# A change to a kernel

A Trainium2 kernel in Tile for eight cores. Each change is traced through the code before it is run; then its result is given, and at the end why.

## The inputs

From the reference program:

~~~python
kernel_name = 'mk_conv_preact_d2_conv_nchw64_d5a6e7'
~~~

The reference program's inputs, by name, type and shape, before any split over the cores:

~~~text
x: bfloat16 [8, 64, 256, 256]
L0_conv_w_LL: bfloat16 [64, 64]
L0_conv_b_LL: bfloat16 [64]
L0_conv_w_LH: bfloat16 [64, 64]
L0_conv_b_LH: bfloat16 [64]
L0_conv_w_HL: bfloat16 [64, 64]
L0_conv_b_HL: bfloat16 [64]
L0_conv_w_HH: bfloat16 [64, 64]
L0_conv_b_HH: bfloat16 [64]
L1_conv_weights1: bfloat16 [64, 64, 32, 32]
L1_conv_weights2: bfloat16 [64, 64, 32, 32]
~~~

## The kernel

This version passes the check below.

~~~python
import math
import ml_dtypes
import numpy as np
from concourse import bass, mybir
from concourse.libnrt import ArmIdentity
from concourse.kernels.custom_comms.operand import get_peer_info
_CORES = ("core_a", "core_b", "hbm")
_RANK_ARM = {a.logical: a for a in (ArmIdentity(k, n=128) for k in range(128))}
BF = mybir.dt.bfloat16
F32 = mybir.dt.float32
ALU = mybir.AluOpType
ACT = mybir.ActivationFunctionType
NB = 8
XR = 6
def input_shard_spec():
    return {
        "x": (None, None, _CORES, None),
        "L1_conv_weights1": (None, None, None, _CORES),
        "L1_conv_weights2": (None, None, None, _CORES),
    }
def _tables():
    n = np.arange(256)
    end = (n == 0) | (n == 255)
    eps_n = np.where(end, 1.0, 2.0)
    low = np.arange(32)
    kk = np.concatenate([low, 224 + low])
    eps_k = np.where((kk == 0) | (kk == 255), 1.0, 2.0)
    cos_l = np.cos(np.pi * n[:, None] * low[None, :] / 255.0)
    cos_k = np.cos(np.pi * n[:, None] * kk[None, :] / 255.0)
    dwf = eps_n[:, None] * cos_l
    dw = np.stack([dwf, dwf[n ^ 1]], 1).reshape(2, 128, 64).transpose(1, 0, 2)
    b01 = np.stack([dwf[0::2].sum(0), dwf[1::2].sum(0)])
    b3 = np.concatenate([-b01.sum(0, keepdims=True), b01]).reshape(3, 8, 4).transpose(0, 2, 1)
    b3 = np.repeat(b3[:, :, :, None], 16, 3).reshape(3, 512).astype(np.float32)
    dh = (eps_n[:, None] * cos_k).reshape(128, 2, 64)
    ck = (cos_k * eps_k[None, :]).T.reshape(2, 2, 16, 128, 2).transpose(1, 0, 2, 4, 3)
    cl = (cos_l * np.where(low == 0, 1.0, 2.0)[None, :]).T
    bf = ml_dtypes.bfloat16
    sgn = np.array([1.0, -1.0])
    mix = np.zeros((2, 64, 2, 2, 2, 64), np.float32)
    bc = np.zeros((4, 2, 3), np.float32)
    for s2 in range(2):
        for a in range(2):
            for eh in range(2):
                for ew in range(2):
                    mix[s2, :, a, eh, ew, :] = 0.25 * sgn[s2 * eh] * sgn[a * ew] * np.eye(64)
                    bc[2 * a + s2, eh, 1 + ew] = 0.5 * sgn[s2 * eh] * sgn[a * ew]
    w1 = np.zeros((128, 774), np.float32)
    w1[:, 0:512] = mix.reshape(128, 512)
    w1[:, 512:640] = np.eye(128)
    w1[:4, 640:646] = bc.reshape(4, 6)
    w2 = np.zeros((128, 640), np.float32)
    w1[:, 646:774] = dw.reshape(128, 128)
    w2[:, 0:128] = dh.reshape(128, 128)
    w2[:64, 128:384] = ck.reshape(64, 256)
    w2[:32, 384:640] = cl
    f = np.zeros((128, 132), np.float32)
    p = np.arange(128)
    f[:, 0:128] = ((p[:, None] % 64) // 2 == (p[None, :] % 64) // 2)
    for q in range(128):
        if q % 32 < 16:
            f[q, 128 + q % 2] = 1.0 / 32.0
            f[q, 130 + q % 2] = 1.0 / (32.0 * 4096.0)
    dc = np.zeros((8, 128, 1), np.float32)
    dc[0, :64, 0] = 510.0 * 510.0
    return w1.astype(bf), w2.astype(bf), f, dc, b3
def kernel(tc, ins, outs):
    nc = tc.nc
    out = outs[0]
    x = ins["x"]
    pid = nc.partition_id()
    t_w1, t_w2, t_f, t_dc, t_b3 = _tables()
    d_w1 = nc.inline_tensor(t_w1, name="tab_w1")
    d_w2 = nc.inline_tensor(t_w2, name="tab_w2")
    d_f = nc.inline_tensor(t_f, name="tab_f")
    d_b3 = nc.inline_tensor(t_b3, name="tab_b3")
    d_dc = nc.inline_tensor(t_dc, name="tab_dc")
    with (
        tc.tile_pool(name="cst", bufs=1) as cst,
        tc.tile_pool(name="wk", bufs=2) as wk,
        tc.tile_pool(name="one", bufs=1) as one,
        tc.tile_pool(name="pb", bufs=2, space=bass.MemoryType.PSUM) as pb,
        tc.tile_pool(name="ps", bufs=2, space=bass.MemoryType.PSUM) as ps,
    ):
        w1t = cst.tile([128, 774], BF, name="w1t")
        w2t = cst.tile([128, 640], BF, name="w2t")
        fc = cst.tile([128, 132], F32, name="fc")
        dcm = cst.tile([128, 1], F32, name="dcm")
        wl1 = cst.tile([128, 64, 128], BF, name="wl1")
        wm = cst.tile([128, 2, 128], F32, name="wm")
        wsum = cst.tile([128, 128], F32, name="wsum")
        bconst = cst.tile([128, 2], F32, name="bconst")
        wn = cst.tile([128, 2, 64], BF, name="wn")
        eps_t = cst.tile([128, 1], F32, name="eps_t")
        b4 = cst.tile([4, 64], BF, name="b4")
        csrc = cst.tile([1, 64], BF, name="csrc")
        cdst = cst.tile([8, NB, 64], BF, name="cdst")
        xb = [cst.tile([128, 16, 256], BF, name=f"xb{i}") for i in range(XR)]
        slots_d = cst.tile([128, 3, 4096], BF, name="slots_d")
        slots_x = [cst.tile([128, 4, 4096], BF, name=f"slots_x{i}") for i in range(2)]
        sg = [cst.tile([128, 2, 128], F32, name=f"sg{i}") for i in range(2)]
        yr = [cst.tile([128, 4, 2, 64], BF, name=f"yr{i}") for i in range(4)]
        b3 = cst.tile([3, 512], F32, name="b3")
        bc3 = cst.tile([3, 128], F32, name="bc3")
        mr3 = [cst.tile([128, 3], F32, name=f"mr3{i}") for i in range(2)]
        gall = [cst.tile([128, 16, 2, 64], BF, name=f"gall{i}") for i in range(3)]
        tz = [cst.tile([128, 64, 2, 2], BF, name=f"tz{i}") for i in range(2)]
        acc = [cst.tile([128, 2, 8], F32, name=f"acc{i}") for i in range(2)]
        mix = w1t[:, 0:512].rearrange("p (a e f) -> p a e f", a=2, e=2)
        idb = w1t[:, 512:640]
        bcf = w1t[0:4, 640:646].rearrange("p (h d) -> p h d", h=2)
        dw = w1t[:, 646:774].rearrange("p (c l) -> p c l", c=2)
        dh = w2t[:, 0:128].rearrange("p (d k) -> p d k", d=2)
        ck = w2t[0:64, 128:384].rearrange("p (d u) -> p d u", d=2)
        cl = w2t[:, 384:640]
        gm = fc[:, 0:128]
        wmode = wl1
        def load_x(b, n=1):
            t = xb[b % XR]
            s = 16 // n
            for j in range(n):
                for d in range(2):
                    nc.sync.dma_start(
                        out=t[64 * d : 64 * d + 64, s * j : s * j + s],
                        in_=x[b].rearrange("c (u d) w -> d c u w", d=2)[d][:, s * j : s * j + s],
                    )
        nc.gpsimd.memset(eps_t[:], 1e-5)
        warm = cst.tile([128, 1], F32, name="warm")
        nc.scalar.activation(out=warm[:], in_=eps_t[:], func=ACT.Sqrt)
        load_x(0, 2)
        for s, nm in enumerate("LL LH HL HH".split()):
            nc.gpsimd.dma_start(out=wn[64 * (s % 2) : 64 * (s % 2) + 64, s // 2], in_=ins["L0_conv_w_" + nm][:, :])
            nc.gpsimd.dma_start(out=b4[s : s + 1, :], in_=ins["L0_conv_b_" + nm][:].rearrange("(p o) -> p o", p=1))
        nc.gpsimd.dma_start(out=dcm[:], in_=d_dc[bass.ds(pid, 1), :, :].rearrange("r p o -> p (r o)"))
        nc.sync.dma_start(out=fc[:], in_=d_f[:, :])
        nc.sync.dma_start(out=w1t[:], in_=d_w1[:, :])
        nc.sync.dma_start(out=b3[:], in_=d_b3[:, :])
        load_x(1, 2)
        nc.sync.dma_start(out=w2t[:], in_=d_w2[:, :])
        def behind(ap):
            nc.sync.keepalive_nop([nc.sync.lower_ap(ap)])
        raw = [xb[XR - 2], xb[XR - 1]]
        prev = w2t[:]
        for o in range(2):
            for h, nm in enumerate(("L1_conv_weights1", "L1_conv_weights2")):
                behind(prev)
                prev = raw[o][64 * h : 64 * h + 64]
                nc.sync.dma_start(out=prev, in_=ins[nm][:, 32 * o : 32 * o + 32].rearrange("i o k l -> i o (k l)"))
        for b in range(2, XR - 2):
            for d in range(2):
                behind(prev)
                prev = xb[b][64 * d : 64 * d + 64]
                nc.sync.dma_start(out=prev, in_=x[b].rearrange("c (u d) w -> d c u w", d=2)[d])
        for i in range(2):
            nc.gpsimd.memset(tz[i][:], 0.0)
            nc.gpsimd.memset(acc[i][:], 0.0)
            nc.gpsimd.memset(mr3[i][:], 0.0)
        nc.gpsimd.memset(csrc[:], 0.0)
        for i in range(3):
            nc.vector.memset(gall[i][:], 0.0)
        recv = [t[:] for t in (slots_d, *slots_x, *sg, *yr, *gall, cdst)]
        with (
            tc.collective(replica_groups=[list(range(8))], shared_outs=recv, sems=10 * NB) as cc,
            tc.manual_schedule(engines={mybir.EngineType.PE, mybir.EngineType.DVE, mybir.EngineType.Activation, mybir.EngineType.Pool, mybir.EngineType.SP}),
        ):
            e1, e2, ey, e3, ec, ls, pd0, pd1, px0, px1 = (cc.sems[i * NB : (i + 1) * NB] for i in range(10))
            flight = []
            def stats_send(st, b, which, sem):
                pst = ps.tile([128, 512], F32, name="sm")
                nc.tensor.matmul(pst[0:2, 0:128], lhsT=st[:], rhs=gm, start=True, stop=True)
                so = wk.tile([2, 128], F32, name=f"so{which}")
                nc.vector.tensor_copy(out=so[:], in_=pst[0:2, 0:128])
                q = 32 * (b % 4)
                dst = sg[which][q : q + 16, b // 4, :]
                n = cc.remote_dma_broadcast_einops(dst, so[:], remote_sem=sem, repeat="R p f -> S (R p) f")
                cc.wait_inc(sem, n, acquire=[dst])
            def stats_recv(b, which):
                q = 32 * (b % 4)
                pst = ps.tile([128, 512], F32, name="sm")
                sel = fc[q : q + 16, 128 + 2 * which : 130 + 2 * which]
                nc.tensor.matmul(pst[:, 0:2], lhsT=sg[which][q : q + 16, b // 4, :], rhs=sel, start=True, stop=True)
                ms = wk.tile([128, 2], F32, name=f"ms{which}")
                nc.vector.tensor_copy(out=ms[:], in_=pst[:, 0:2])
                r = wk.tile([128, 1], F32, name=f"r{which}")
                nc.vector.scalar_tensor_tensor(out=r[:], in0=ms[:, 0:1], scalar=ms[:, 0:1], in1=ms[:, 1:2], op0=ALU.mult, op1=ALU.subtract)
                nc.vector.tensor_scalar(out=r[:], in0=r[:], scalar1=0.0, scalar2=None, op0=ALU.min)
                nc.scalar.activation(out=r[:], in_=r[:], func=ACT.Sqrt, bias=eps_t[:], scale=-1.0)
                nc.vector.reciprocal(out=r[:], in_=r[:])
                return ms, r
            def spectrum(b):
                t = xb[b % XR]
                sp = spec[b] = wk.tile([128, 2, 4, 8, 16], BF, name="spec", bufs=3)
                for uh in range(2):
                    xts = []
                    for wc in range(2):
                        xt = one.tile([128, 8, 128], BF, name="xt", bufs=4)
                        xts.append(xt)
                        pt = pb.tile([128, 8, 128], BF, name="pt")
                        for u in range(8):
                            nc.tensor.transpose(pt[:, u], t[:, 8 * uh + u, 128 * wc : 128 * wc + 128], idb)
                        if (uh, wc) == (0, 1):
                            nc.vector.tensor_copy(out=xt[:], in_=pt[:])
                        else:
                            nc.scalar.copy(out=xt[:], in_=pt[:])
                        yield ((0.55, 0, 0.9, 0, 0.55), (0.55, 1.13, 0, 0, 2.0), (0.55, 0, 0.9, 0, 0.55), (0.55, 0, 0.9, 0, 2.0))[2 * uh + wc]
                    pd_ = ps.tile([128, 512], F32, name="sm")
                    pv = pd_[:].rearrange("p (u f) -> p u f", u=8)
                    for u in range(8):
                        for wc in range(2):
                            nc.tensor.matmul(pv[:, u], lhsT=xts[wc][:, u, :], rhs=dw[:, wc], start=wc == 0, stop=wc == 1)
                    for i in range(2):
                        nc.scalar.copy(
                            out=sp[:, i, :, :, 8 * uh : 8 * uh + 8],
                            in_=pd_[:].rearrange("p (u t s j) -> p t j s u", u=8, t=2, s=8)[:, i])
                    if uh == 0:
                        yield (0.7, 0, 0.7, 0, 0.7)
                done_sp[b] = True
                yield (0.7, 0, 0.7, 0)
            def s1(b):
                t = xb[b % XR]
                st6 = wk.tile([128, 8, 6], F32, name="st6")
                for i in range(8):
                    nc.vector.bn_stats(out=st6[:, i, :], in_=t[:, 2 * i : 2 * i + 2, :].rearrange("p u w -> p (u w)"))
                    yield (0, 0.6, 0, 0) if i < 7 else (0.4, 0.7, 0, 0.1)
                st = wk.tile([128, 2], F32, name="st1")
                nc.vector.bn_aggr(out=st[:], in_=st6[:].rearrange("p a b -> p (a b)"))
                nc.vector.scalar_tensor_tensor(out=st[:, 1:2], in0=st[:, 0:1], scalar=st[:, 0:1], in1=st[:, 1:2], op0=ALU.mult, op1=ALU.add)
                stats_send(st, b, 0, e1[b])
            def prep_weights():
                pst = ps.tile([128, 512], F32, name="sm")
                pw = pst[:, 0:256].rearrange("p (e h o) -> p e h o", e=2, h=2)
                for dy in range(2):
                    for eh in range(2):
                        for a in range(2):
                            nc.tensor.matmul(pw[64 * dy : 64 * dy + 64, :, eh ^ dy, :], lhsT=wn[:, a, :], rhs=mix[:, a, eh, :], start=a == 0, stop=a == 1)
                for h in range(2):
                    nc.tensor.matmul(pst[64 * h : 64 * h + 64, 256:258], lhsT=b4[:], rhs=bcf[:, h, 1:3], start=True, stop=True)
                    nc.tensor.matmul(pst[0:3, 384 + 64 * h : 448 + 64 * h], lhsT=bcf[:, h, :], rhs=b4[:], start=True, stop=True)
                nc.scalar.copy(out=wm[:].rearrange("p a b -> p (a b)"), in_=pst[:, 0:256])
                nc.scalar.copy(out=bconst[:], in_=pst[:, 256:258])
                nc.scalar.copy(out=bc3[:], in_=pst[0:3, 384:512])
                nc.gpsimd.tensor_tensor(out=wsum[:], in0=wm[:, 0], in1=wm[:, 1], op=ALU.add)
            def s2(b):
                t = xb[b % XR]
                ms, r = stats_recv(b, 0)
                a = wk.tile([128, 2, 128], BF, name="a")
                nc.vector.tensor_scalar(out=a[:], in0=wm[:], scalar1=r[:], scalar2=None, op0=ALU.mult)
                mr = mr3[b % 2]
                nc.vector.tensor_tensor(out=mr[:, 0:1], in0=ms[:, 0:1], in1=r[:], op=ALU.mult)
                pst = ps.tile([128, 512], F32, name="sm")
                nc.tensor.matmul(pst[:, 0:1], lhsT=wsum[:], rhs=mr[:, 0:1], start=True, stop=True)
                nc.tensor.matmul(pst[0:3, 128:256], lhsT=mr[:], rhs=wsum[:], start=True, stop=True)
                mwr = wk.tile([128, 1], F32, name="mwr")
                nc.vector.tensor_copy(out=mwr[:], in_=pst[:, 0:1])
                bias = wk.tile([128, 2], F32, name="bias")
                nc.vector.tensor_scalar(out=bias[:], in0=bconst[:], scalar1=mwr[:], scalar2=None, op0=ALU.subtract)
                row = wk.tile([3, 128], F32, name="row")
                nc.vector.tensor_tensor(out=row[:], in0=pst[0:3, 128:256], in1=bc3[:], op=ALU.add)
                ac = acc[b % 2]
                def group(g):
                    xv = t[:, 4 * g : 4 * g + 4, :].rearrange("p u (v d) -> p d u v", d=2)
                    big = pb.tile([128, 2, 512], F32, name="big")
                    for dx in range(2):
                        for k in range(2):
                            nc.tensor.matmul(big[:, dx], lhsT=a[:, dx ^ k, :], rhs=xv[:, k], start=k == 0, stop=(k == 1 and dx == 0))
                        if dx:
                            nc.tensor.matmul(big[:, dx], lhsT=idb, rhs=xv[:, dx], start=False, stop=True)
                    for dx in range(2):
                        src = big[:, dx].rearrange("p (u v) -> p u v", u=4)
                        ao = ac[:, 0, 2 * g + dx : 2 * g + dx + 1]
                        if dx:
                            nc.scalar.activation(out=xv[:, dx], in_=src, func=ACT.Identity, bias=bias[:, dx : dx + 1], scale=1.0, accum_out=ao)
                        else:
                            nc.vector.scalar_tensor_tensor(out=xv[:, dx], in0=src, scalar=bias[:, dx : dx + 1], in1=xv[:, dx], op0=ALU.add, op1=ALU.add, accum_out=ao)
                def square(g):
                    junk = one.tile([128, 1024], BF, name="junk")
                    v = t[:, 4 * g : 4 * g + 4, :].rearrange("p u w -> p (u w)")
                    if b == 0 and g % 2:
                        nc.vector.scalar_tensor_tensor(out=junk[:], in0=v, scalar=1.0, in1=v, op0=ALU.mult, op1=ALU.mult, accum_out=ac[:, 1, g : g + 1])
                    else:
                        nc.scalar.activation(out=junk[:], in_=v, func=ACT.Square, accum_out=ac[:, 1, g : g + 1])
                sq = [(0, 1.1, 0, 0) if b == 0 and g % 2 else (0, 0, 1.05, 0) for g in range(4)]
                yield (1.4, 0.67, 0.67, 0, 1.4)
                group(0)
                yield (1.4, 0.67, 0.67, 0, 1.4)
                group(1)
                yield sq[0] + (0.1,)
                square(0)
                yield (2.0, 0.6, 0, 0.1, 2.0, lambda: done_sp[b])
                sp = spec[b]
                py = ps.tile([128, 512], F32, name="sm")
                for j in range(4):
                    o = py[:, 128 * j : 128 * j + 128]
                    z0, z1 = (sp[:, i, j].rearrange("p s u -> p (s u)") for i in range(2))
                    nc.tensor.matmul(o, lhsT=z0, rhs=a[:, 0, :], start=True, stop=False)
                    nc.tensor.matmul(o, lhsT=z1, rhs=a[:, 1, :], start=False, stop=False)
                    nc.tensor.matmul(o, lhsT=z0, rhs=idb, start=False, stop=False)
                    nc.tensor.matmul(o, lhsT=b3[:, 128 * j : 128 * j + 128], rhs=row[:], start=False, stop=True)
                ys = wk.tile([128, 512], BF, name="ys")
                nc.vector.tensor_copy(out=ys[:], in_=py[:])
                n = cc.remote_dma_broadcast_einops(
                    yr[b % 4][:].rearrange("p j d o -> p (j d o)"), ys[:], remote_sem=ey[b],
                    rearrange="R (S u) f -> S (R u) f", sizes={"S": 8, "u": 16})
                cc.wait_inc(ey[b], n, acquire=[yr[b % 4][:]])
                yield (1.4, 0.67, 0.67, 0, 1.4)
                group(2)
                yield sq[1] + (0.1,)
                square(1)
                yield (1.4, 0.67, 0.67, 0, 1.4)
                group(3)
                conv[b] = True
                yield sq[2]
                square(2)
                yield sq[3]
                square(3)
                yield (0.3, 0.4, 0, 0.1)
                st = wk.tile([128, 2], F32, name="st2")
                nc.vector.tensor_reduce(out=st[:], in_=ac[:], op=ALU.add, axis=mybir.AxisListType.X)
                stats_send(st, b, 1, e2[b])
            def s3(b):
                y = yr[b % 4]
                pst = ps.tile([128, 512], F32, name="sm")
                for l in range(4):
                    for h in range(2):
                        for d in range(2):
                            nc.tensor.matmul(
                                pst[64 * h : 64 * h + 64, 32 * l : 32 * l + 32],
                                lhsT=y[:, l, d, :], rhs=dh[:, d, 32 * h : 32 * h + 32],
                                start=d == 0, stop=d == 1)
                ms, r = stats_recv(b, 1)
                md = wk.tile([128, 1], F32, name="md")
                nc.vector.tensor_tensor(out=md[:], in0=ms[:, 0:1], in1=dcm[:], op=ALU.mult)
                z = tz[b % 2]
                zv = z[:].rearrange("p (k l) m h -> p k l m h", l=4)
                for h in range(2):
                    q = slice(64 * h, 64 * h + 64)
                    src = pst[q, 0:128].rearrange("p (l m k) -> p k l m", l=4, m=2)
                    nc.vector.tensor_scalar(out=zv[q, :, :, :, h], in0=src, scalar1=r[q], scalar2=None, op0=ALU.mult)
                nc.vector.tensor_scalar(out=z[0:64, 0, 0, 0:1], in0=pst[0:64, 0:1], scalar1=md[0:64], scalar2=r[0:64], op0=ALU.subtract, op1=ALU.mult)
                yield (1.9, 0.35, 0, 0, None, lambda: spread[0] == 16)
                pf = ps.tile([128, 512], F32, name="sm")
                for m in range(64):
                    nc.tensor.matmul(pf[:, 4 * m : 4 * m + 4], lhsT=wmode[:, m, :], rhs=z[:, m].rearrange("p m h -> p (m h)"), start=True, stop=True)
                f = wk.tile([128, 4, 4, 16], BF, name="f")
                nc.vector.tensor_copy(out=f[:], in_=pf[:, 0:256].rearrange("p (k l j) -> p l j k", k=16, l=4))
                yield (0.45, 0.35, 0.3, 0)
                ptt = pb.tile([128, 8, 128], BF, name="pt")
                for l in range(4):
                    nc.tensor.transpose(ptt[0:64, l, :], f[:, l].rearrange("p j k -> p (j k)"), idb)
                ft = wk.tile([64, 4, 64], BF, name="ft")
                tv = ptt[:, 0:4, :].rearrange("p l (o m) -> p m l o", m=2)
                nc.vector.tensor_copy(out=ft[0:32], in_=tv[0:32, 0])
                nc.scalar.copy(out=ft[32:64], in_=tv[32:64, 1])
                yield (0.45, 0.35, 0.3, 0.1, None, lambda: b < 2 or done4[b - 2] == 4)
                pg = ps.tile([128, 512], F32, name="sm")
                gs = wk.tile([128, 2, 4, 64], BF, name="gs")
                for d in range(2):
                    nc.tensor.matmul(pg[:, 256 * d : 256 * d + 256], lhsT=ck[:, d, :], rhs=ft[:].rearrange("p l o -> p (l o)"), start=True, stop=True)
                nc.scalar.copy(out=gs[:, 0].rearrange("p l o -> p (l o)"), in_=pg[:, 0:256])
                nc.vector.tensor_copy(out=gs[:, 1].rearrange("p l o -> p (l o)"), in_=pg[:, 256:512])
                ga = gall[b % 3]
                if b:
                    nc.gpsimd.keepalive_nop([nc.gpsimd.lower_ap(gall[(b - 1) % 3][0:32])])
                if b >= 2:
                    nc.gpsimd.clobber_nop([nc.gpsimd.lower_ap(gall[(b + 1) % 3][0:32])])
                n = 0
                for d in range(2):
                    n += cc.remote_dma_broadcast_einops(
                        ga[0:32, :, d, :], gs[:, d], remote_sem=e3[b],
                        rearrange="R (S u) l o -> S (R l) u o", sizes={"S": 8, "u": 16})
                cc.wait_inc(e3[b], n, acquire=[ga[0:32]])
            def s4(b):
                t = xb[b % XR]
                ga = gall[b % 3]
                for g in range(4):
                    big = pb.tile([128, 4, 256], F32, name="big")
                    for u in range(4):
                        if u >= 2:
                            nc.tensor.matmul(big[:, u, :], lhsT=idb, rhs=t[:, 4 * g + u, :], start=True, stop=False)
                        nc.tensor.matmul(big[:, u, :], lhsT=ga[:, 4 * g + u].rearrange("p d o -> p (d o)"), rhs=cl, start=u < 2, stop=True)
                    dst = t[:, 4 * g : 4 * g + 4, :]
                    nc.vector.tensor_tensor(out=dst[:, 0:2], in0=big[:, 0:2], in1=dst[:, 0:2], op=ALU.add)
                    nc.scalar.copy(out=dst[:, 2:4], in_=big[:, 2:4])
                    done4[b] += 1
                    if g < 3:
                        yield (0.9, 0.6, 0.5, 0, 0.9)
            def credit(b):
                nc.gpsimd.clobber_nop([nc.gpsimd.lower_ap(slots_d[:]), nc.gpsimd.lower_ap(slots_x[b % 2][:])])
                n = cc.remote_dma_broadcast_einops(cdst[:, b, :], csrc[:], remote_sem=ec[b], repeat="R p f -> S (R p) f")
                cc.wait_inc(ec[b], n, acquire=[cdst[:, b, :]])
                nc.gpsimd.clobber_nop([nc.gpsimd.lower_ap(cdst[:, b, :])])
            def write(b, src, r, u0, u1):
                us = 0.091 * (u1 - u0)
                for d in range(2):
                    ahead, k = 0.0, len(flight)
                    while k and ahead < 3.0:
                        k -= 1
                        ahead += flight[k][1]
                    if ahead >= 3.0 and k:
                        nc.sync.clobber_nop([nc.sync.lower_ap(flight[k - 1][0])])
                    dst = out[b].rearrange("o (r u d) w -> r d o u w", r=8, d=2)[r, d][:, u0:u1]
                    part = src[64 * d : 64 * d + 64]
                    flight.append((part, us))
                    nc.sync.dma_start(out=dst, in_=part, cond=pid == 0)
            def peer(base, r):
                return get_peer_info(_RANK_ARM[base + r].pa, _RANK_ARM[base].pa)
            def sent(b, r, base):
                cc.wait_inc(ls[b], 2 * peer(base, r).peer_dma_mask.bit_count(), acquire_for_writing=[xb[b % XR][:]], block_collective=True)
            def send(b, h):
                t = xb[b % XR]
                flat = t[:].rearrange("p u w -> p (u w)")
                sx = slots_x[b % 2]
                w = slice(2048 * h, 2048 * h + 2048)
                sd, px = (pd0, pd1)[h][b], (px0, px1)[h][b]
                for arm in tc.SwitchCoreId([mybir.EngineType.Pool], n=128):
                    r = arm.logical % 8
                    base = arm.logical - r
                    if r:
                        if h == 0 and b >= 2:
                            sent(b - 2, r, base)
                        p = peer(base, r)
                        dst, sem = (slots_d[:, r - 1, w], sd) if r < 4 else (sx[:, r - 4, w], px)
                        cc.remote_dma(dst, flat[:, w], remote_sem=sem, local_sem=ls[b], pid=p.peer_pid, routing_id=p.peer_routing_id, dma_engine_mask=p.peer_dma_mask)
                    else:
                        got = [sum(peer(base, q).peer_dma_mask.bit_count() for q in qs) for qs in (range(1, 4), range(4, 8))]
                        cc.wait_inc(sd, got[0], acquire=[slots_d[:, :, w]])
                        cc.wait_inc(px, got[1], acquire=[sx[:, :, w]])
            def writes(b):
                t = xb[b % XR]
                sx = slots_x[b % 2]
                def part(tile, i, h):
                    return tile[:, i, 2048 * h : 2048 * h + 2048].rearrange("p (u w) -> p u w", u=8)
                for h in range(2):
                    write(b, t[:, 8 * h : 8 * h + 8], 0, 8 * h, 8 * h + 8)
                for h in range(2):
                    for r in range(1, 4):
                        write(b, part(slots_d, r - 1, h), r, 8 * h, 8 * h + 8)
                    if b == 0:
                        for r in range(4, 8):
                            write(b, part(sx, r - 4, h), r, 8 * h, 8 * h + 8)
                if b:
                    for h in range(2):
                        for r in range(4, 8):
                            write(b, part(sx, r - 4, h), r, 8 * h, 8 * h + 8)
            done4 = [0] * NB
            done_sp = [False] * NB
            conv = [False] * NB
            spec = [None] * NB
            ended = [[False] * NB for _ in range(4)]
            loaded = [9.0, 12.0, 25.0, 29.0] + [None] * (NB - 4)
            out_at = [None] * NB
            clock = [0.0]
            def image(b):
                stages = (s1, s2, s3, s4)
                first = ((0, 0.6, 0, 0), (0.3, 1.0, 0.2, 0), (1.2, 1.8, 0.2, 0), (0.9, 0.6, 0.5, 0, 0.9))
                ready = (
                    lambda: loaded[b] is not None and (b == 0 or ended[0][b - 1]),
                    lambda: b == 0 or conv[b - 1],
                    lambda: b == 0 or ended[2][b - 1],
                    lambda: b == 0 or ended[3][b - 1],
                )
                for i in range(4):
                    c = first[i] + (None,) * (5 - len(first[i])) + (ready[i],)
                    yield c, (2.5 if i else 0.0), ((lambda: loaded[b]) if i == 0 else None)
                    for c in stages[i](b):
                        yield c, 0.15, None
                    ended[i][b] = True
            def prelude(b):
                yield (0.55, 0, 0.9, 0, 0.55, lambda: loaded[b] is not None and (b < 2 or conv[b - 2]) and (b == 0 or done_sp[b - 1])), 0.0, lambda: loaded[b]
                for c in spectrum(b):
                    yield c, 0.0, None
            def sender(b):
                for h in range(2):
                    def ok(h=h):
                        return done4[b] >= 2 * h + 2 and (b == 0 or out_at[b - 1] is not None)
                    yield (0, 0, 0, 0.1, None, ok), 0.5, (lambda: 0.0 if b == 0 else out_at[b - 1] + 12.0)
                    if h == 0 and b:
                        credit(b)
                    send(b, h)
                if 2 <= b and b - 2 + XR < NB:
                    load_x(b - 2 + XR)
                    loaded[b - 2 + XR] = clock[0] + 8.0
                writes(b)
                out_at[b] = max(clock[0] + 3.0, 0.0 if b == 0 else out_at[b - 1] + 23.3)
            spread = [0]
            def spreader():
                for o in range(2):
                    v = raw[o][:].rearrange("p u w -> p (u w)").rearrange("p (c q) -> p q c", q=64)
                    for i in range(8):
                        dst, src = wl1[:, 8 * i : 8 * i + 8, 64 * o : 64 * o + 64], v[:, 8 * i : 8 * i + 8]
                        on_act = i % 3 == 2
                        yield ((0, 0, 0.55, 0) if on_act else (0, 0, 0, 0.9)), 0.0, (19.0 if o == 0 and i == 0 else None)
                        if on_act:
                            nc.scalar.copy(out=dst, in_=src)
                        else:
                            nc.gpsimd.tensor_copy(out=dst, in_=src)
                        spread[0] += 1
                for b in range(XR - 2, XR):
                    load_x(b)
                    loaded[b] = clock[0] + 4.0 + 4.0 * (b - XR + 2)
            def drive(gens):
                free = [0.0] * 4
                live = []
                def step(entry, at):
                    try:
                        c, pre, floor = next(entry["g"])
                    except StopIteration:
                        live.remove(entry)
                        return
                    entry.update(c=tuple(c) + (None,) * (6 - len(c)), at=at + pre, floor=floor)
                for rank, g in gens:
                    e = {"g": g, "rank": rank}
                    live.append(e)
                    step(e, 0.0)
                while live:
                    best = None
                    for e in live:
                        c = e["c"]
                        if c[5] is not None and not c[5]():
                            continue
                        at = e["at"]
                        fl = e["floor"]
                        if fl is not None:
                            fl = fl() if callable(fl) else fl
                            at = max(at, fl)
                        lead = next((i for i in range(4) if c[i] > 0), 3)
                        at = max(at, free[lead])
                        if any(
                            o["rank"] < e["rank"] and o["floor"] is None and at < o["at"] and (o["c"][5] is None or o["c"][5]())
                            and any(c[i] > 0 and o["c"][i] > 0 and at + c[i] > o["at"] + 0.3 for i in range(4))
                            for o in live
                        ):
                            at += 0.8
                        key = (at, e["rank"])
                        if best is None or key < best[0]:
                            best = (key, e)
                    assert best is not None, "no step can run"
                    (at, _), e = best
                    c = e["c"]
                    end = at
                    for i in range(4):
                        if c[i] > 0:
                            free[i] = max(free[i], at + (0.3 if end > at else 0.0)) + c[i]
                            end = max(end, free[i])
                    clock[0] = at
                    step(e, at + c[4] if c[4] is not None else end)
            prep_weights()
            drive([(b, image(b)) for b in range(NB)] + [(b + 0.3, prelude(b)) for b in range(NB)] + [(b - 0.5, sender(b)) for b in range(NB)] + [(NB, spreader())])
            for arm in tc.SwitchCoreId([mybir.EngineType.Pool], n=128):
                r = arm.logical % 8
                if r:
                    for b in range(NB - 2, NB):
                        sent(b, r, arm.logical - r)
~~~

## The check

Each version is built for the chip and then run in the instruction-level simulator with its race detector on. The run must end, and the outputs must be finite and agree with the reference within bounds. A version can fail by a data race, a semaphore race, a deadlock, NaN or inf, wrong values, a read of memory that it has not written, or a refusal by the build. The simulator fills memory that was never written with NaN and refuses most reads of bytes that still belong to an earlier tile. Tile gives a tile its slot at its first write; tiles of one tag take their slots in the order in which the code first writes them, while other ready work may be reordered; a deadlock over slots is found when the kernel is built.

## Change 1, to the kernel above

~~~diff
--- before.py
+++ after.py
@@ -198,11 +198,11 @@
                         pt = pb.tile([128, 8, 128], BF, name="pt")
                         for u in range(8):
                             nc.tensor.transpose(pt[:, u], t[:, 8 * uh + u, 128 * wc : 128 * wc + 128], idb)
-                        if (uh, wc) == (0, 1):
+                        if wc and b:
                             nc.vector.tensor_copy(out=xt[:], in_=pt[:])
                         else:
                             nc.scalar.copy(out=xt[:], in_=pt[:])
-                        yield ((0.55, 0, 0.9, 0, 0.55), (0.55, 1.13, 0, 0, 2.0), (0.55, 0, 0.9, 0, 0.55), (0.55, 0, 0.9, 0, 2.0))[2 * uh + wc]
+                        yield
                     pd_ = ps.tile([128, 512], F32, name="sm")
                     pv = pd_[:].rearrange("p (u f) -> p u f", u=8)
                     for u in range(8):
@@ -212,20 +212,18 @@
                         nc.scalar.copy(
                             out=sp[:, i, :, :, 8 * uh : 8 * uh + 8],
                             in_=pd_[:].rearrange("p (u t s j) -> p t j s u", u=8, t=2, s=8)[:, i])
-                    if uh == 0:
-                        yield (0.7, 0, 0.7, 0, 0.7)
-                done_sp[b] = True
-                yield (0.7, 0, 0.7, 0)
+                    yield
             def s1(b):
                 t = xb[b % XR]
                 st6 = wk.tile([128, 8, 6], F32, name="st6")
                 for i in range(8):
                     nc.vector.bn_stats(out=st6[:, i, :], in_=t[:, 2 * i : 2 * i + 2, :].rearrange("p u w -> p (u w)"))
-                    yield (0, 0.6, 0, 0) if i < 7 else (0.4, 0.7, 0, 0.1)
+                    yield
                 st = wk.tile([128, 2], F32, name="st1")
                 nc.vector.bn_aggr(out=st[:], in_=st6[:].rearrange("p a b -> p (a b)"))
                 nc.vector.scalar_tensor_tensor(out=st[:, 1:2], in0=st[:, 0:1], scalar=st[:, 0:1], in1=st[:, 1:2], op0=ALU.mult, op1=ALU.add)
                 stats_send(st, b, 0, e1[b])
+                yield
             def prep_weights():
                 pst = ps.tile([128, 512], F32, name="sm")
                 pw = pst[:, 0:256].rearrange("p (e h o) -> p e h o", e=2, h=2)
@@ -243,6 +241,7 @@
             def s2(b):
                 t = xb[b % XR]
                 ms, r = stats_recv(b, 0)
+                yield
                 a = wk.tile([128, 2, 128], BF, name="a")
                 nc.vector.tensor_scalar(out=a[:], in0=wm[:], scalar1=r[:], scalar2=None, op0=ALU.mult)
                 mr = mr3[b % 2]
@@ -259,14 +258,14 @@
                 ac = acc[b % 2]
                 def group(g):
                     xv = t[:, 4 * g : 4 * g + 4, :].rearrange("p u (v d) -> p d u v", d=2)
-                    big = pb.tile([128, 2, 512], F32, name="big")
+                    bigs = [pb.tile([128, 512], F32, name="big", bufs=4) for _ in range(2)]
                     for dx in range(2):
                         for k in range(2):
-                            nc.tensor.matmul(big[:, dx], lhsT=a[:, dx ^ k, :], rhs=xv[:, k], start=k == 0, stop=(k == 1 and dx == 0))
+                            nc.tensor.matmul(bigs[dx][:], lhsT=a[:, dx ^ k, :], rhs=xv[:, k], start=k == 0, stop=(k == 1 and dx == 0))
                         if dx:
-                            nc.tensor.matmul(big[:, dx], lhsT=idb, rhs=xv[:, dx], start=False, stop=True)
+                            nc.tensor.matmul(bigs[dx][:], lhsT=idb, rhs=xv[:, dx], start=False, stop=True)
                     for dx in range(2):
-                        src = big[:, dx].rearrange("p (u v) -> p u v", u=4)
+                        src = bigs[dx][:].rearrange("p (u v) -> p u v", u=4)
                         ao = ac[:, 0, 2 * g + dx : 2 * g + dx + 1]
                         if dx:
                             nc.scalar.activation(out=xv[:, dx], in_=src, func=ACT.Identity, bias=bias[:, dx : dx + 1], scale=1.0, accum_out=ao)
@@ -279,14 +278,12 @@
                         nc.vector.scalar_tensor_tensor(out=junk[:], in0=v, scalar=1.0, in1=v, op0=ALU.mult, op1=ALU.mult, accum_out=ac[:, 1, g : g + 1])
                     else:
                         nc.scalar.activation(out=junk[:], in_=v, func=ACT.Square, accum_out=ac[:, 1, g : g + 1])
-                sq = [(0, 1.1, 0, 0) if b == 0 and g % 2 else (0, 0, 1.05, 0) for g in range(4)]
-                yield (1.4, 0.67, 0.67, 0, 1.4)
+                yield
                 group(0)
-                yield (1.4, 0.67, 0.67, 0, 1.4)
+                yield
                 group(1)
-                yield sq[0] + (0.1,)
                 square(0)
-                yield (2.0, 0.6, 0, 0.1, 2.0, lambda: done_sp[b])
+                yield
                 sp = spec[b]
                 py = ps.tile([128, 512], F32, name="sm")
                 for j in range(4):
@@ -302,23 +299,22 @@
                     yr[b % 4][:].rearrange("p j d o -> p (j d o)"), ys[:], remote_sem=ey[b],
                     rearrange="R (S u) f -> S (R u) f", sizes={"S": 8, "u": 16})
                 cc.wait_inc(ey[b], n, acquire=[yr[b % 4][:]])
-                yield (1.4, 0.67, 0.67, 0, 1.4)
+                square(1)
+                yield
                 group(2)
-                yield sq[1] + (0.1,)
-                square(1)
-                yield (1.4, 0.67, 0.67, 0, 1.4)
+                yield
                 group(3)
-                conv[b] = True
-                yield sq[2]
                 square(2)
-                yield sq[3]
+                yield
                 square(3)
-                yield (0.3, 0.4, 0, 0.1)
                 st = wk.tile([128, 2], F32, name="st2")
                 nc.vector.tensor_reduce(out=st[:], in_=ac[:], op=ALU.add, axis=mybir.AxisListType.X)
                 stats_send(st, b, 1, e2[b])
+                yield
             def s3(b):
                 y = yr[b % 4]
+                ms, r = stats_recv(b, 1)
+                yield
                 pst = ps.tile([128, 512], F32, name="sm")
                 for l in range(4):
                     for h in range(2):
@@ -327,7 +323,6 @@
                                 pst[64 * h : 64 * h + 64, 32 * l : 32 * l + 32],
                                 lhsT=y[:, l, d, :], rhs=dh[:, d, 32 * h : 32 * h + 32],
                                 start=d == 0, stop=d == 1)
-                ms, r = stats_recv(b, 1)
                 md = wk.tile([128, 1], F32, name="md")
                 nc.vector.tensor_tensor(out=md[:], in0=ms[:, 0:1], in1=dcm[:], op=ALU.mult)
                 z = tz[b % 2]
@@ -337,13 +332,13 @@
                     src = pst[q, 0:128].rearrange("p (l m k) -> p k l m", l=4, m=2)
                     nc.vector.tensor_scalar(out=zv[q, :, :, :, h], in0=src, scalar1=r[q], scalar2=None, op0=ALU.mult)
                 nc.vector.tensor_scalar(out=z[0:64, 0, 0, 0:1], in0=pst[0:64, 0:1], scalar1=md[0:64], scalar2=r[0:64], op0=ALU.subtract, op1=ALU.mult)
-                yield (1.9, 0.35, 0, 0, None, lambda: spread[0] == 16)
+                yield
                 pf = ps.tile([128, 512], F32, name="sm")
                 for m in range(64):
                     nc.tensor.matmul(pf[:, 4 * m : 4 * m + 4], lhsT=wmode[:, m, :], rhs=z[:, m].rearrange("p m h -> p (m h)"), start=True, stop=True)
                 f = wk.tile([128, 4, 4, 16], BF, name="f")
                 nc.vector.tensor_copy(out=f[:], in_=pf[:, 0:256].rearrange("p (k l j) -> p l j k", k=16, l=4))
-                yield (0.45, 0.35, 0.3, 0)
+                yield
                 ptt = pb.tile([128, 8, 128], BF, name="pt")
                 for l in range(4):
                     nc.tensor.transpose(ptt[0:64, l, :], f[:, l].rearrange("p j k -> p (j k)"), idb)
@@ -351,7 +346,7 @@
                 tv = ptt[:, 0:4, :].rearrange("p l (o m) -> p m l o", m=2)
                 nc.vector.tensor_copy(out=ft[0:32], in_=tv[0:32, 0])
                 nc.scalar.copy(out=ft[32:64], in_=tv[32:64, 1])
-                yield (0.45, 0.35, 0.3, 0.1, None, lambda: b < 2 or done4[b - 2] == 4)
+                yield
                 pg = ps.tile([128, 512], F32, name="sm")
                 gs = wk.tile([128, 2, 4, 64], BF, name="gs")
                 for d in range(2):
@@ -369,21 +364,24 @@
                         ga[0:32, :, d, :], gs[:, d], remote_sem=e3[b],
                         rearrange="R (S u) l o -> S (R l) u o", sizes={"S": 8, "u": 16})
                 cc.wait_inc(e3[b], n, acquire=[ga[0:32]])
+                yield
             def s4(b):
                 t = xb[b % XR]
                 ga = gall[b % 3]
                 for g in range(4):
-                    big = pb.tile([128, 4, 256], F32, name="big")
-                    for u in range(4):
-                        if u >= 2:
-                            nc.tensor.matmul(big[:, u, :], lhsT=idb, rhs=t[:, 4 * g + u, :], start=True, stop=False)
-                        nc.tensor.matmul(big[:, u, :], lhsT=ga[:, 4 * g + u].rearrange("p d o -> p (d o)"), rhs=cl, start=u < 2, stop=True)
-                    dst = t[:, 4 * g : 4 * g + 4, :]
-                    nc.vector.tensor_tensor(out=dst[:, 0:2], in0=big[:, 0:2], in1=dst[:, 0:2], op=ALU.add)
-                    nc.scalar.copy(out=dst[:, 2:4], in_=big[:, 2:4])
-                    done4[b] += 1
-                    if g < 3:
-                        yield (0.9, 0.6, 0.5, 0, 0.9)
+                    for h in range(2):
+                        big = pb.tile([128, 2, 256], F32, name="big", bufs=4)
+                        for i in range(2):
+                            u = 4 * g + 2 * h + i
+                            if h:
+                                nc.tensor.matmul(big[:, i, :], lhsT=idb, rhs=t[:, u, :], start=True, stop=False)
+                            nc.tensor.matmul(big[:, i, :], lhsT=ga[:, u].rearrange("p d o -> p (d o)"), rhs=cl, start=h == 0, stop=True)
+                        dst = t[:, 4 * g + 2 * h : 4 * g + 2 * h + 2, :]
+                        if h:
+                            nc.scalar.copy(out=dst, in_=big[:])
+                        else:
+                            nc.vector.tensor_tensor(out=dst, in0=big[:], in1=dst, op=ALU.add)
+                    yield
             def credit(b):
                 nc.gpsimd.clobber_nop([nc.gpsimd.lower_ap(slots_d[:]), nc.gpsimd.lower_ap(slots_x[b % 2][:])])
                 n = cc.remote_dma_broadcast_einops(cdst[:, b, :], csrc[:], remote_sem=ec[b], repeat="R p f -> S (R p) f")
@@ -442,110 +440,72 @@
                     for h in range(2):
                         for r in range(4, 8):
                             write(b, part(sx, r - 4, h), r, 8 * h, 8 * h + 8)
-            done4 = [0] * NB
-            done_sp = [False] * NB
-            conv = [False] * NB
             spec = [None] * NB
-            ended = [[False] * NB for _ in range(4)]
-            loaded = [9.0, 12.0, 25.0, 29.0] + [None] * (NB - 4)
-            out_at = [None] * NB
-            clock = [0.0]
-            def image(b):
-                stages = (s1, s2, s3, s4)
-                first = ((0, 0.6, 0, 0), (0.3, 1.0, 0.2, 0), (1.2, 1.8, 0.2, 0), (0.9, 0.6, 0.5, 0, 0.9))
-                ready = (
-                    lambda: loaded[b] is not None and (b == 0 or ended[0][b - 1]),
-                    lambda: b == 0 or conv[b - 1],
-                    lambda: b == 0 or ended[2][b - 1],
-                    lambda: b == 0 or ended[3][b - 1],
-                )
-                for i in range(4):
-                    c = first[i] + (None,) * (5 - len(first[i])) + (ready[i],)
-                    yield c, (2.5 if i else 0.0), ((lambda: loaded[b]) if i == 0 else None)
-                    for c in stages[i](b):
-                        yield c, 0.15, None
-                    ended[i][b] = True
-            def prelude(b):
-                yield (0.55, 0, 0.9, 0, 0.55, lambda: loaded[b] is not None and (b < 2 or conv[b - 2]) and (b == 0 or done_sp[b - 1])), 0.0, lambda: loaded[b]
-                for c in spectrum(b):
-                    yield c, 0.0, None
-            def sender(b):
-                for h in range(2):
-                    def ok(h=h):
-                        return done4[b] >= 2 * h + 2 and (b == 0 or out_at[b - 1] is not None)
-                    yield (0, 0, 0, 0.1, None, ok), 0.5, (lambda: 0.0 if b == 0 else out_at[b - 1] + 12.0)
-                    if h == 0 and b:
-                        credit(b)
-                    send(b, h)
-                if 2 <= b and b - 2 + XR < NB:
-                    load_x(b - 2 + XR)
-                    loaded[b - 2 + XR] = clock[0] + 8.0
-                writes(b)
-                out_at[b] = max(clock[0] + 3.0, 0.0 if b == 0 else out_at[b - 1] + 23.3)
-            spread = [0]
-            def spreader():
+            def spread():
                 for o in range(2):
                     v = raw[o][:].rearrange("p u w -> p (u w)").rearrange("p (c q) -> p q c", q=64)
                     for i in range(8):
                         dst, src = wl1[:, 8 * i : 8 * i + 8, 64 * o : 64 * o + 64], v[:, 8 * i : 8 * i + 8]
-                        on_act = i % 3 == 2
-                        yield ((0, 0, 0.55, 0) if on_act else (0, 0, 0, 0.9)), 0.0, (19.0 if o == 0 and i == 0 else None)
-                        if on_act:
+                        if i % 2:
                             nc.scalar.copy(out=dst, in_=src)
                         else:
                             nc.gpsimd.tensor_copy(out=dst, in_=src)
-                        spread[0] += 1
-                for b in range(XR - 2, XR):
-                    load_x(b)
-                    loaded[b] = clock[0] + 4.0 + 4.0 * (b - XR + 2)
-            def drive(gens):
-                free = [0.0] * 4
-                live = []
-                def step(entry, at):
-                    try:
-                        c, pre, floor = next(entry["g"])
-                    except StopIteration:
-                        live.remove(entry)
-                        return
-                    entry.update(c=tuple(c) + (None,) * (6 - len(c)), at=at + pre, floor=floor)
-                for rank, g in gens:
-                    e = {"g": g, "rank": rank}
-                    live.append(e)
-                    step(e, 0.0)
-                while live:
-                    best = None
-                    for e in live:
-                        c = e["c"]
-                        if c[5] is not None and not c[5]():
-                            continue
-                        at = e["at"]
-                        fl = e["floor"]
-                        if fl is not None:
-                            fl = fl() if callable(fl) else fl
-                            at = max(at, fl)
-                        lead = next((i for i in range(4) if c[i] > 0), 3)
-                        at = max(at, free[lead])
-                        if any(
-                            o["rank"] < e["rank"] and o["floor"] is None and at < o["at"] and (o["c"][5] is None or o["c"][5]())
-                            and any(c[i] > 0 and o["c"][i] > 0 and at + c[i] > o["at"] + 0.3 for i in range(4))
-                            for o in live
-                        ):
-                            at += 0.8
-                        key = (at, e["rank"])
-                        if best is None or key < best[0]:
-                            best = (key, e)
-                    assert best is not None, "no step can run"
-                    (at, _), e = best
-                    c = e["c"]
-                    end = at
-                    for i in range(4):
-                        if c[i] > 0:
-                            free[i] = max(free[i], at + (0.3 if end > at else 0.0)) + c[i]
-                            end = max(end, free[i])
-                    clock[0] = at
-                    step(e, at + c[4] if c[4] is not None else end)
+                            yield
+            def tail(b):
+                if 2 <= b and b - 2 + XR < NB:
+                    load_x(b - 2 + XR)
+                writes(b)
+            gens = {k: [f(b) for b in range(NB)] for k, f in (("bn", s1), ("sp", spectrum), ("s2", s2), ("s3", s3), ("s4", s4))}
+            gens["sw"] = [spread()]
+            def go(k, b, n=1):
+                if b < len(gens[k]):
+                    for _ in range(n):
+                        next(gens[k][b], None)
+            def slots(*rows):
+                for row in rows:
+                    for item in row:
+                        if callable(item):
+                            item()
+                        else:
+                            go(*item)
+            go("bn", 0, 4)
+            go("sp", 0, 2)
+            go("bn", 0, 4)
+            go("sp", 0, 3)
+            go("bn", 0)
             prep_weights()
-            drive([(b, image(b)) for b in range(NB)] + [(b + 0.3, prelude(b)) for b in range(NB)] + [(b - 0.5, sender(b)) for b in range(NB)] + [(NB, spreader())])
+            go("sp", 0)
+            slots(
+                [("bn", 1), ("sp", 1)],
+                [("bn", 1), ("sp", 1), ("sw", 0)],
+                [("s2", 0), ("sw", 0)],
+                [("s2", 0), ("sp", 1), ("sw", 0)],
+                [("s2", 0), ("sw", 0)],
+                [("s2", 0), ("bn", 1), ("sw", 0)],
+                [("s2", 0), ("sp", 1)],
+                [("s2", 0), ("bn", 1), ("sp", 1)],
+                [("s2", 0), ("bn", 1), ("sw", 0)],
+                [("s2", 0), ("bn", 1), ("sp", 1), ("sw", 0)],
+                [("bn", 1, 3), ("sw", 0, 2)],
+            )
+            for b in range(XR - 2, XR):
+                load_x(b)
+            for b in range(NB):
+                n = b + 1
+                m = b + 2
+                slots(
+                    [("s2", n), ("sp", m), ("s3", b), ("bn", m)],
+                    [("s3", b), ("s2", n), ("sp", m), ("bn", m)],
+                    [("s3", b), ("s2", n), ("bn", m)],
+                    [("s3", b), ("s2", n), ("sp", m), ("bn", m)],
+                    [("s3", b), ("s2", n), ("bn", m)],
+                    [("s2", n), ("sp", m), ("bn", m)],
+                    [("s2", n), ("sp", m), ("bn", m)],
+                    [("s4", b), ("bn", m, 2)],
+                    [("s2", n), ("s4", b), (lambda: b and credit(b)), (lambda: send(b, 0)), ("sp", m)],
+                    [("s4", b)],
+                    [("s4", b), (lambda: send(b, 1)), (lambda: tail(b))],
+                )
             for arm in tc.SwitchCoreId([mybir.EngineType.Pool], n=128):
                 r = arm.logical % 8
                 if r:
~~~

### Trace

1. The diff in order.
- `spectrum`: the `pt` to `xt` copy engine now depends on `if wc and b`; yields become bare; `done_sp` goes.
- `s1`: one bare yield per `bn_stats`, and one after `stats_send`.
- `s2`: a yield after `stats_recv`; `group` uses two one-bank `big` tiles with `bufs=4`; `square(0)` joins the `group(1)` segment, `square(1)` moves before `group(2)`, and `square(2)` joins the `group(3)` segment.
- `s3`: `stats_recv(b, 1)` moves to the front; conditions on `spread` and `done4` go.
- `s4`: each `big` splits into two [128, 2, 256] tiles.
- Driver: `image`, `prelude`, `sender`, `spreader` and `drive` give way to `spread`, `tail`, `gens`, `go` and a fixed `slots` table.

2. PSUM space. Tag `big` was 2 slots of 4 KiB, which is 4 banks. It is now 4 slots of 128 × 512 × 4 B = 2 KiB per partition, again 4 banks; `[128, 2, 256]` F32 is also 2 KiB. `pt` takes 2 banks (8·128·2 B = 2 KiB each) and `sm` takes 2. The total is 8 of 8, so it fits.

3. Does each generator finish? Removed conditions make this a matter of counting `next` calls.
- `spectrum` has 6 segments: two transposes and one `pd_` block per `uh`. Image 0 gets 2+3+1 = 6. Image 1 gets rows 1, 2, 4, 7, 8 and 10 of the prologue, 6. In the main loop `("sp", m)` is in rows 1, 2, 4, 6, 7 and 9, 6.
- `s1` has 9. Image 0 gets 4+4+1. Image 1 gets rows 1, 2, 6, 8, 9, 10 and then 3, 9. The loop gives seven rows plus 2, 9.
- `s2` has 8: receive, `a`, group 0, group 1 with square 0, `py` with square 1, group 2, group 3 with square 2, then square 3 with the send. Image 0 gets prologue rows 3 to 10, 8. The loop gives rows 1–7 and 9, 8.
- `s3` has 5 and gets rows 1–5. `s4` has 4 and gets rows 8–11.

4. `spread` is called through `("sw", 0)` seven times singly and then with 2, nine in all, against 16 copies. Is `wl1` left partly unwritten? The added `yield` is indented under `else:`, after `nc.gpsimd.tensor_copy`. Odd `i` takes the scalar branch and does not yield. So there are 8 yields: call 1 does i=0, call 2 does i=1 and 2, call 5 does i=7 of o=0 and i=0 of o=1, call 8 does i=5 and 6, and call 9 does the last i=7 and ends. All 16 copies are emitted before `load_x(4)` and `load_x(5)` overwrite `raw`, and before the `s3(0)` read of `wmode`.

5. Raw image against in-place overwrite. `group` writes `xv` into `t`, while `spectrum` and `bn_stats` need the unmodified `t`. For image 0 all of `sp` and `bn` precede the first `("s2", 0)`. Image 1 ends both in the prologue, and `s2(1)` starts in loop b=0. Image 2 ends `bn` in row 8 and `sp` in row 9 of b=0; `s2(2)` starts at b=1. Image 7 is the same at b=5 and b=6. `spec[b]` is filled before `sp = spec[b]`; at most two spectra are live against `bufs=3`.

6. Reload of the ring. `tail(2)` loads image 6 into `xb[0]`, and `tail(3)` loads image 7 into `xb[1]`. Their first readers are `bn` in loops b=4 and b=5. Before `tail(2)`, `send(2, 0)` runs `sent(0, ...)` with `acquire_for_writing=[xb[0]]`, and rank 0's output DMA from `xb[0]` is an ordinary tracked read. The old `sender` kept this same order: send, load, `writes`.

7. `group` in detail. Both `bigs` are filled before either evacuation, so every read of `xv[:, 0]` and `xv[:, 1]` is emitted ahead of the in-place writes, and Tile carries that dependency. `bigs[0]` has k=0 start and k=1 stop; `bigs[1]` adds `idb` with `stop=True`. VectorE and ScalarE then read different banks. `square(1)` before `group(2)` reads rows 4–7, which `group(1)` finished.

8. `s4` in detail. With g=0, h=1, i=0, u is 2: `idb` starts, `ga[:, 2]` adds. Then u=3 starts in the same bank and clears its bits. Does that lose u=2? The Trainium skill's PSUM page says that such a start clears bits and not data, and u=2 is already complete. For h=0 each matmul has `start=True` and VectorE adds the residual. The last trip, g=3, h=1, covers rows 14–15. The `dst` slices match the tile shape.

9. Remote buffers without credits. `yr[b % 4]` is overwritten for image b+4 by `s2(b+4)` in loop b+3. A sender's `ys` depends on `a`, which depends on `e1[b+4]` from every core. Each core's `e1[b+4]` comes from a matmul emitted in loop b+2, after the `s3(b)` matmuls of loop b on TensorE; the TensorE page states that matmuls start and complete in program order. The read therefore ends first.

10. `gall` has three buffers. Was the removed `done4[b - 2] == 4` an ordering that is now lost? `s3(b)` reaches its clobber in row 5 of loop b, while `s4(b-2)` ended in loop b-2, so `clobber_nop` on `gall[(b + 1) % 3]` still follows those reads in the program. At b=3, `keepalive_nop` on `gall[2]` requires `e3[2]`, which each core sent after clobbering `gall[0]`. The handshake holds.

11. Removed sender conditions. `send(b, 0)` comes after two `s4` segments, which are rows 0–7, exactly half 0's 2048 elements. `send(b, 1)` comes after four. `credit(b)` precedes `send(b, 0)` for b ≥ 1 and follows `writes(b-1)` emitted in `tail(b-1)`. The lambdas run at once, so they see the current `b`.

12. Deadlock. All cores emit the same order, and every wait needs only sends emitted at or before its own place: `e1[b]` before `s2(b)`, `e2[b]` in row 9 of loop b-1 before `s3(b)` in row 1, `e3[b]` in row 5 before `s4(b)` in row 8. Rank 0's `got` waits match peers' sends at the same place. `sm`, `pt` and `big` tiles are consumed in the segment that fills them; `xt` holds two of four slots per half. No cycle forms.

13. Names and semaphores. `done4`, `conv`, `done_sp`, `loaded`, `clock` and `out_at` have no surviving reader. `prep_weights` now follows `stats_send` of image 0, which uses only `gm`; `wm`, `wsum`, `bconst` and `bc3` are written before the second segment of `s2(0)`. Each semaphore remains one per image, and `pd0`, `pd1`, `px0` and `px1` also one per half, with counts untouched.

14. Weighing. No fault was found. The riskiest place is the nine calls that must complete `wl1`, closed by the `yield` under `else:`. Next is the reuse of `gall`, closed by the keepalive and clobber pair with `s4(b-2)` two loops earlier. The forecast is a pass, with remaining doubt in the unseen collective primitives.

Verdict before the run: it passes the check (chance of passing: 88 in 100).

### Result

The version passed the check.

## Why change 1 passed

A near version read memory that it had not written, or went out of bounds:

~~~text
concourse.bass_interp.WorkerFailure: Worker process crashed during simulation: 1 (exit code 1), 2 (exit code 1), 3 (exit code 1), 4 (exit code 1), 6 (exit code 1), 7 (exit code 1), 8 (exit code 1)
Worker 1 raised RuntimeError: Attempt to read data for sbuf tensor wl1_120 (id: 10) accessed memory that's partially uninitialized
(The other workers' errors are in this exception's `raised`, and on stderr.)
~~~

From that version to this one:

~~~diff
--- before.py
+++ after.py
@@ -487,5 +487,5 @@
                 [("s2", 0), ("bn", 1), ("sw", 0)],
                 [("s2", 0), ("bn", 1), ("sp", 1), ("sw", 0)],
-                [("bn", 1, 3), ("sw", 0)],
+                [("bn", 1, 3), ("sw", 0, 2)],
             )
             for b in range(XR - 2, XR):
~~~

The place that could most easily have broken is `wl1`, the weight table that `s3` reads as `wmode`. The old driver held that read back with `lambda: spread[0] == 16`; the change removes it, so only the count of `("sw", 0)` calls completes the table.

`spread` makes 16 copies. Its `yield` stands under `else:`, so only even `i` yields: 8 yields, and 9 calls to reach the end. The prologue has seven single calls plus `("sw", 0, 2)`, which is nine. The ninth call makes the final odd copy, `o` = 1, `i` = 7, and the generator ends. No later row calls `sw`.

The near version had `("sw", 0)` in the last row, so eight calls. It stopped at the eighth yield, and `wl1[:, 56:64, 64:128]` was never written. The matmuls over `wmode[:, m, :]` for m = 56 to 63 read it, which fits "wl1_120 ... partially uninitialized". The message names the tensor, and the printed code reads `wl1` nowhere else than in these matmuls over `wmode`.

The deciding rule comes from the code: a Python generator emits nothing beyond its last `next`. That an unwritten read stops the run comes from the message. The near version's effect on a chip: not run.

The trace in hindsight. The forecast was right. Step 4 decided it: it placed the `yield` under `else:`, counted 8 yields against nine calls, and saw that the ninth call makes the last copy; the near version's message confirms exactly that margin. One detail of step 6 is false: in the first row of the loop `("sp", m)` stands before `("bn", m)`, so the first readers of the reloaded `xb[0]` and `xb[1]` are the transposes of `spectrum`, not `bn`; they run in the same loops b=4 and b=5, after the loads, so the step's conclusion holds. Recounted and found right: 8 banks, the 6, 9, 8, 5 and 4 segments of `spectrum`, `s1`, `s2`, `s3` and `s4`, and the reloads into `xb[0]` and `xb[1]`. Step 14 left doubt about collective primitives that are not printed; the pass settles it for the simulator only. In step 12 the `got` waits are only declarations, since `cc.wait_inc` by default holds no engine.

To carry over. When a guard that counts finished work is replaced by a fixed table of `next` calls, count the generator's yields by their indentation and check that the calls number one more than the yields wherever work follows the last yield.
